# A change to a kernel

A Trainium2 kernel in raw Bass. Each change is traced through the code before it is run; then its result is given, and at the end why.

## The inputs

The reference program's inputs, by name, type and shape:

~~~text
x: float32 [8, 128, 512]
ctx_4096: float32 [8, 128, 512]
L0_attn_w_in: float32 [1284, 512]
L0_attn_conv_w: float32 [768, 4]
L0_attn_conv_b: float32 [768]
L0_attn_A_log: float32 [4]
L0_attn_D: float32 [4]
L0_attn_dt_bias: float32 [4]
L0_attn_w_out: float32 [512, 512]
L0_attn_ln1_w: float32 [512]
L0_attn_ln2_w: float32 [512]
L0_attn_gate_w: float32 [1792, 512]
L0_attn_up_w: float32 [1792, 512]
L0_attn_down_w: float32 [512, 1792]
L0_ffn_W_up: float32 [512, 512]
L0_ffn_gate_w: float32 [4, 512]
L0_ffn_expert_bias: float32 [4]
L0_ffn_lora_A: float32 [4, 8, 512]
L0_ffn_lora_B: float32 [4, 512, 8]
~~~

## The kernel

This version passes the check below. Parts that the changes do not touch are left out, as marked.

~~~python
from contextlib import ExitStack
import concourse.bass as bass
from concourse import mybir
F32 = mybir.dt.float32
F32R = mybir.dt.float32r
BF16 = mybir.dt.bfloat16
ALU = mybir.AluOpType
ACT = mybir.ActivationFunctionType
AX = mybir.AxisListType
LN_EXP = "natural_log_exp_and_others"
P = 128
D = 512
DC = D // P
B = 8
L = 128
TOK = B * L
HALF = TOK // 2
HB = B // 2
H = 4
INTER = 1792
NM = INTER // P
E = 4
RANK = 8
EPS = 1e-5
FUTURE = 1e30
CH = 1024
N_IN = 11
N_CONV = 6
IN_CHUNKS = (N_IN + 1) // 2
OUT_CHUNK = IN_CHUNKS
GU_CHUNK = OUT_CHUNK + 2
LOOP_CHUNK = GU_CHUNK + 2
RAW = 3
SEGS = ((0, 8), (8, 10), (10, 12), (12, 14))
END_SEGS = ((0, 8), (8, 9), (9, 10), (10, 11), (11, 14))
IN_ORDER = ((0, 0), (1, 0), (0, 1), (1, 1)) + tuple((m, hf) for m in range(2, N_IN) for hf in range(2))
N_CONST = 11
def raw_slot(n):
    return (n - LOOP_CHUNK) % RAW
def build(nc, x, ctx, ctxT, wstream, conv_w, conv_b, a_log, d_skip, dt_bias, ln1_w, ln2_w,
          gate_lora, expert_bias, lora_b, out):
    es = ExitStack()
    with es:
        def sb(name, shape, dt=F32):
            return es.enter_context(nc.sbuf_tensor(name, shape, dt))
        def sem(name):
            return es.enter_context(nc.semaphore(name))
# ... lines 48 to 52 left out
        wdS_t = sb("wdS", [P, 2 * NM * D], F32R)
        wdS = wdS_t[:, :].rearrange("p (s n) -> p s n", s=2)
# ... lines 55 to 57 left out
        big = sb("big", [P, NM * TOK])
        raw = sb("raw", [P, RAW, CH])
        tmp = sb("tmp", [P, 7 * D])
        szT = big[:, 0:4096].rearrange("p (h t) -> p h t", h=H)
        lb = big[0:3 * E * RANK, 0:D]
        cT = big[:, 4096:8192].rearrange("p (h t) -> p h t", h=H)
        xT = big[:, 8192:9216]
        bT = big[:, 9216:10240]
        dI = big[:, 10240:10752].rearrange("p (h q) -> p h q", h=H)
        dec = big[:, 10752:11776].rearrange("p (b h q) -> p b h q", b=2, h=H)
        negcs = big[0:H, 11776:12800]
        spare = big[:, 12800:13312].bitcast(BF16)
        sq_out = spare[:, 0:D]
        future = spare[:, D:2 * D].rearrange("p (h q) -> p h q", h=H)
        ln1r = big[:, 13312:13824]
        ln2r = big[:, 13824:14336]
        hid = big[:, :].rearrange("p (t n) -> p t n", t=B)
        hn = tmp[:, 0:1024].rearrange("p (b n) -> p b n", b=2)
        acc = tmp[:, 1024:2048].rearrange("p (b n) -> p b n", b=2)
        dt_row = tmp[0:H, 2048:3072]
        sel = tmp[0:H, 3072:3584].rearrange("p (h q) -> p h q", h=H)
        u1 = tmp[:, 0:512]
        u2 = tmp[:, 512:1536].rearrange("p (b n) -> p b n", b=2)
        u3 = tmp[:, 1536:2048]
        qT = tmp[:, 2048:2560]
        u_last = qT
        x2T = tmp[:, 2560:3072]
        ex = tmp[:, 3072:3200]
        exT = tmp[:, 3200:3328]
        zm = tmp[:, 3328:3456]
        stats = tmp[:, 3456:3474].rearrange("p (k s) -> p k s", k=3)
        lg = tmp[:, 3488:3488 + 3 * E].rearrange("p (k e) -> p k e", k=3)
        idle = dec[:, 0, 0:2, :].bitcast(BF16)
        xb = sb("xb", [P, 2, P + 2 * H])
        ident = sb("ident", [P, P])
        identb = sb("identb", [P, P], BF16)
        ones = sb("ones", [H, P])
        small = sb("small", [P, 23])
        epsc = small[:, 0:1]
        onec = small[:, 1:2]
        cw = sb("cw", [P, N_CONV, 4])
        cb = sb("cb", [P, N_CONV])
        dsk = small[:, 5:5 + H]
        dtb = small[0:H, 2:3]
        alog = small[0:H, 3:4]
        expa = small[0:H, 4:5]
        ga = sb("ga", [P, DC, E + E * RANK])
        zmT = sb("zmT", [3 * E * RANK, P], F32R)
        lbS = sb("lbS", [3 * E * RANK, D], F32R)
        eb = sb("eb", [P, E])
        codes = sb("codes", [P, E])
        ssq = sb("ssq", [P, 2, B])
        rst = sb("rst", [P, 2, B])
        mv = small[:, 17:23].rearrange("p (k s) -> p k s", k=3)
        lrs = small[:, 9:12]
        sm = small[:, 12:15]
        gm = small[:, 15:17]
        bank = [es.enter_context(nc.psum_tensor(f"bank{i}", [P, D], F32)) for i in range(8)]
# ... lines 116 to 121 left out
        pool_setup = sem("pool_setup")
        zm_clear = sem("zm_clear")
        vec_setup = sem("vec_setup")
        idle_ok = sem("idle_ok")
        expa_ok = sem("expa_ok")
        w_hi = sem("w_hi")
        w_lo = sem("w_lo")
        ring_lo = sem("ring_lo")
        sq1, lr1, rs1, hn1 = sem("sq1"), sem("lr1"), sem("rs1"), sem("hn1")
        hT_ps, hT_hi, hT_lo = sem("hT_ps"), sem("hT_hi"), sem("hT_lo")
        ip_done, ip_used, z_done = sem("ip_done"), sem("ip_used"), sem("z_done")
        sp_step, sp_exp, sp_ln = sem("sp_step"), sem("sp_exp"), sem("sp_ln")
        dt_ok, a_ok, cs_ok = sem("dt_ok"), sem("a_ok"), sem("cs_ok")
        cv_init, cv_tap, cv_done = sem("cv_init"), sem("cv_tap"), sem("cv_done")
        s1_done, xb_ok, dec_exp = sem("s1_done"), sem("xb_ok"), sem("dec_exp")
        att_ok, attd_ok, y_ps, y_gated = sem("att_ok"), sem("attd_ok"), sem("y_ps"), sem("y_gated")
        y_hi, y_lo = sem("y_hi"), sem("y_lo")
        op_done, h_ok, hx_ok = sem("op_done"), sem("h_ok"), sem("hx_ok")
        sq2, lr2, rs2, hn2 = sem("sq2"), sem("lr2"), sem("rs2"), sem("hn2")
        h2_ps, h2_hi, h2_lo = sem("h2_ps"), sem("h2_hi"), sem("h2_lo")
        gu_done, sg_ok, hid_ok = sem("gu_done"), sem("sg_ok"), sem("hid_ok")
        lb_ok = sem("lb_ok")
        hid_hi, hid_lo, down_ps = sem("hid_hi"), sem("hid_lo"), sem("down_ps")
# ... lines 145 to 151 left out
        block = es.enter_context(nc.Block())
        def tok(b):
            return bass.ts(b, L)
        def token_cols(t, part):
            return colsT[:, t // HB, part, :, bass.ts(t % HB, P)]
        def half(hf):
            return bass.ts(hf, HALF)
        def blocks(ap):
            return ap.rearrange("p (c q) -> p c q", c=DC)
        def context(t):
            return (big[:, bass.ds(t * (NM * P), D)], big[:, bass.ds(t * (NM * P) + D, D)])
        @block.sync
        def _(sp):
            def load_chunk(n):
                sp.dma_start(raw[:, raw_slot(n), :], wstream[n]).then_inc(raw_in[raw_slot(n)], 16)
            for t in range(2):
                sp.dma_start(rows[:, t, :], x[t]).then_inc(x_in[t], 16)
            sp.dma_start(ln1r, ln1_w.partition_broadcast(P)).then_inc(ln1_in, 16)
            for t in range(2, HB):
                sp.dma_start(rows[:, t, :], x[t]).then_inc(x_in[t], 16)
            load_chunk(0)
            for dst, src in ((alog[:, :], a_log), (dtb[:, :], dt_bias), (cw[:, :, :], conv_w),
                             (cb[:, :], conv_b), (dsk[:, :], d_skip.partition_broadcast(P)),
                             (ln2r, ln2_w.partition_broadcast(P)), (ga[:, :, :], gate_lora),
                             *((lb[bass.ts(i, E * RANK), :], lora_b) for i in range(3)),
                             (eb[:, :], expert_bias.partition_broadcast(P))):
                sp.dma_start(dst, src).then_inc(const_in, 16)
            for t in range(HB, B):
                sp.dma_start(rows[:, t, :], x[t]).then_inc(x_in[t], 16)
            load_chunk(1)
            load_chunk(2)
            for n in range(RAW, LOOP_CHUNK):
                sp.wait_ge(w_lo, n - RAW + 1)
                load_chunk(n)
            for i in range(RAW):
                sp.wait_ge(w_lo, LOOP_CHUNK + i - RAW + 1)
                load_chunk(LOOP_CHUNK + i)
            with sp.Fori(1, NM // 2) as j:
                chunks = [sp.snap(3 * j + (LOOP_CHUNK + i)) for i in range(RAW)]
                for i in range(RAW):
                    if i == 0:
                        sp.wait_ge(w_lo, j + LOOP_CHUNK)
                    else:
                        sp.wait_ge(ring_lo, 2 * j + (i - 2))
                    sp.dma_start(raw[:, i, :], wstream[bass.ds(chunks[i], 1)]
                                 .rearrange("a p n -> (a p) n")).then_inc(raw_in[i], 16)
            for t in range(B):
                sp.wait_ge(hid_lo, t + 1)
                if t >= 2:
                    sp.wait_ge(ctx_in[t % 2], 32 * (t // 2))
                keyT, key = context(t)
                sp.dma_start(keyT, ctxT[t]).then_inc(ctx_in[t % 2], 16)
                sp.dma_start(key, ctx[t]).then_inc(ctx_in[t % 2], 16)
            sp.wait_ge(stored, 16 * B)
        @block.gpsimd
        def _(pool):
            pool.memset(ident[:, :], 0.0).then_inc(pool_setup, 1)
            pool.memset(sel, 1.0).then_inc(pool_setup, 1)
            pool.wait_ge(pool_setup, 2)
            pool.affine_select(out=ident[:, :], in_=ident[:, :], compare_op=ALU.not_equal, fill=1.0,
                               base=0, pattern=[[-1, P]], channel_multiplier=1).then_inc(pool_setup, 1)
            pool.affine_select(out=sel, in_=sel, compare_op=ALU.is_equal, fill=0.0,
                               base=0, pattern=[[-1, H], [0, P]], channel_multiplier=1).then_inc(pool_setup, 1)
            pool.memset(future, 0.0).then_inc(pool_setup, 1)
            pool.wait_ge(pool_setup, 5)
            pool.tensor_copy(identb[:, :], ident[:, :]).then_inc(pool_setup, 1)
            pool.affine_select(out=future, in_=future, compare_op=ALU.is_ge, fill=FUTURE, base=0,
                               pattern=[[0, H], [1, L]], channel_multiplier=-1).then_inc(pool_setup, 1)
            for e in range(E):
                mm = pool.memset(codes[:, e:e + 1], float(E - e))
            mm.then_inc(pool_setup, 1)
            def lo_part(n, dst, hi):
                pool.wait_ge(w_hi, n + 1)
                pool.tensor_tensor(dst, raw[:, raw_slot(n), :], hi.bitcast(F32), ALU.subtract).then_inc(w_lo, 1)
            for n in range(IN_CHUNKS):
                lo_part(n, ringS[:, n % 2, 1, :], ringS[:, n % 2, 0, :])
                if n == 0:
                    pool.wait_ge(const_in, 16 * N_CONST)
                    pool.tensor_copy(lbS[:, :], lb[:, :]).then_inc(lb_ok, 1)
                    pool.wait_ge(lb_ok, 1)
                    third = slice(2 * E * RANK, 3 * E * RANK)
                    pool.tensor_tensor(lbS[third, :], lb[third, :], lbS[third, :].bitcast(F32), ALU.subtract) \
                        .then_inc(lb_ok, 1)
                    pool.wait_ge(lb_ok, 2)
            def skip(b):
                d = dec[:, b % 2, :, :]
                if b == 0:
                    pool.wait_ge(vec_setup, 2)
                pool.wait_ge(att_ok, H * (b + 1))
                pool.tensor_tensor(d, d, dI, ALU.add).then_inc(attd_ok, 1)
            def residual(b):
                pool.wait_ge(h_ok, b + 1)
                pool.tensor_tensor(rows[:, b, :], rows[:, b, :], acc[:, b % 2, :], ALU.add).then_inc(hx_ok, 1)
            skip(0)
            skip(1)
            for i in range(2):
                lo_part(OUT_CHUNK + i, wdS[:, 1, bass.ts(i, CH)], wdS[:, 0, bass.ts(i, CH)])
            for b in range(B + 1):
                if b + 2 < B:
                    skip(b + 2)
                if b >= 1:
                    residual(b - 1)
                if b == 4:
                    for i in range(2):
                        lo_part(GU_CHUNK + i, ringS[:, i, 1, :], ringS[:, i, 0, :])
            pool.memset(zm, 0.0).then_inc(zm_clear, 1)
            with pool.Fori(0, NM // 2) as j:
                pool.wait_ge(w_hi, 3 * j + (LOOP_CHUNK + 1))
                pool.tensor_tensor(wdS_t[:, bass.ds(j * CH + NM * D, CH)], raw[:, 0, :],
                                   wdS_t[:, bass.ds(j * CH, CH)].bitcast(F32), ALU.subtract).then_inc(w_lo, 1)
        N_DVE_IP = 2 + 2 * N_CONV
        IN_BANK = [2 + n % 6 if n <= N_DVE_IP else (7, 2, 3, 4)[(n - N_DVE_IP - 1) % 4] for n in range(2 * N_IN)]
        def conv_product(i):
            return IN_ORDER.index((1 + i // 2, i % 2))
        def three_pass(pe, ps, a_hi, a_lo, b_hi, b_lo, first, last):
            pe.matmul(ps, a_hi, b_lo, start=first, stop=False)
            pe.matmul(ps, a_hi, b_hi, start=False, stop=False)
            return pe.matmul(ps, a_lo, b_hi, start=False, stop=last)
        @block.tensor
        def _(pe):
            def turn_h(t):
                pe.wait_ge(hn1, t + 1)
                if t >= 2:
                    pe.wait_ge(hT_lo, t - 1)
                for c in range(DC):
                    mm = pe.transpose(bank[t % 2][:, bass.ts(c, P)], hn[:, t % 2, bass.ts(c, P)], ident[:, :])
                mm.then_inc(hT_ps, 1)
            def in_proj(n, parts=1, part=0):
                m, hf = IN_ORDER[n]
                width = HALF // parts
                pe.wait_ge(w_lo, m // 2 + 1)
                pe.wait_ge(hT_lo, HB * hf + (part + 1) * HB // parts)
                for before in range(n - 1, -1, -1):
                    if IN_BANK[before] == IN_BANK[n]:
# ... lines 286 to 290 left out
                w = ringS[:, (m // 2) % 2, :, bass.ts(m % 2, D)]
                q = bass.ts(part, width)
                for c in range(DC):
                    mm = three_pass(pe, bank[IN_BANK[n]][:, bass.ts(part, width)], w[:, 0, bass.ts(c, P)],
                                    w[:, 1, bass.ts(c, P)], colsT[:, hf, 0, c, q], colsT[:, hf, 1, c, q],
                                    c == 0, c == DC - 1)
                if part == parts - 1:
                    mm.then_inc(ip_done, 1)
            def scores_of(b):
                pe.wait_ge(cs_ok, b + 1)
                if b >= 2:
                    pe.wait_ge(dec_exp, H * (b - 1))
                pe.matmul(bank[b % 2][:, :], identb[:, :], future, start=True, stop=False)
                for h in range(H):
                    pe.matmul(bank[b % 2][:, bass.ts(h, L)], sel[:, h, :], negcs[:, tok(b)],
                              start=False, stop=(h == H - 1))
                pe.wait_ge(cv_done, 2 * N_CONV - 1 + b // HB)
                if b == 0:
                    pe.wait_ge(ip_used, N_DVE_IP)
                else:
                    pe.wait_ge(xb_ok, b)
                pe.transpose(bank[5][:, 0:P], xT[:, tok(b)], ident[:, :])
                pe.transpose(bank[5][:, P:P + H], negcs[:, tok(b)], ident[0:H, 0:H])
                pe.transpose(bank[5][:, P + H:P + 2 * H], dt_row[:, tok(b)], ident[0:H, 0:H])
                if b >= 1:
                    pe.wait_ge(att_ok, H * b)
                pe.matmul(bank[6][:, :], bT[:, tok(b)], cT[:, :, tok(b)], start=True, stop=True).then_inc(s1_done, 1)
            def y_of(b):
                pe.wait_ge(attd_ok, b + 1)
                pe.wait_ge(xb_ok, b + 1)
                if b >= 1:
                    pe.wait_ge(y_gated, b)
                else:
                    pe.wait_ge(z_done, 6)
                pe.matmul(bank[7][:, :], xb[:, b % 2, 0:P], dec[:, b % 2, :, :], start=True, stop=True) \
                    .then_inc(y_ps, 1)
# ... lines 327 to 338 left out
            def turn_h2(b, bk):
                pe.wait_ge(hn2, b + 1)
                if b >= 1:
                    pe.wait_ge(h2_lo, b if bk == 4 else B - 2)
                for c in range(DC):
                    mm = pe.transpose(bank[bk][:, bass.ts(c, P)], acc[:, b % 2, bass.ts(c, P)], ident[:, :])
                mm.then_inc(h2_ps, 1)
            def gate_up(par, hf, parts=(0, 1)):
                for g in parts:
                    for c in range(DC):
                        col = g * D + c * P
                        mm = three_pass(pe, bank[4 * par + 2 * hf + g][:, :],
                                        ringS[:, par, 0, col:col + P], ringS[:, par, 1, col:col + P],
                                        colsT[:, hf, 0, c, :], colsT[:, hf, 1, c, :], c == 0, c == DC - 1)
                if g == 1:
                    mm.then_inc(gu_done, 1)
            def keep_warm(count, bk, weights, values):
                for _ in range(count):
                    pe.matmul(bank[bk][:, :], weights, values, start=True, stop=True)
            zeros = (7, idle[:, 0, 0:P], idle)
            WARM = (4, 4, 2, 2, 2)
            pe.wait_ge(idle_ok, 1)
            keep_warm(12, *zeros)
            pe.wait_ge(pool_setup, 8)
            turn_h(0)
            turn_h(1)
            keep_warm(WARM[0], *zeros)
            turn_h(2)
            keep_warm(WARM[1], *zeros)
            in_proj(0, 2, 0)
            turn_h(3)
            in_proj(1, 2, 0)
            keep_warm(WARM[2], *zeros)
# ... lines 372 to 388 left out
            for b in range(B + 1):
# ... lines 390 to 393 left out
                if b == B - 1:
                    pe.wait_ge(w_lo, LOOP_CHUNK)
                    pe.wait_ge(h2_lo, HB)
                    gate_up(0, 0, (0,))
                if b == B:
# ... lines 399 to 432 left out
            def turn_x1(t):
                pe.wait_ge(ln_out[0], t + 1)
                for c in range(DC):
                    mm = pe.transpose(bank[2][:, bass.ts(c, P)], u1[:, bass.ts(c, P)], ident[:, :])
                mm.then_inc(q_ps, 1)
            def attend(t, par):
                pe.wait_ge(q_ok, t + 1)
                pe.wait_ge(ctx_in[par], 16 * (t + 2 - par))
                keyT, _ = context(t)
                for c in range(DC):
                    mm = pe.matmul(bank[4][:, 0:P], qT[:, bass.ts(c, P)], blocks(keyT)[:, c, :],
                                   start=(c == 0), stop=(c == DC - 1))
                mm.then_inc(sc_ps, 1)
            def turn_ex(t):
                pe.wait_ge(ex_ok, t + 1)
                pe.transpose(bank[4][:, P:2 * P], ex, ident[:, :]).then_inc(exT_ps, 1)
            def mix(t):
                pe.wait_ge(exT_ok, t + 1)
                _, key = context(t)
                pe.matmul(bank[5][:, :], exT, key, start=True, stop=True).then_inc(pv_ps, 1)
            def turn_x2(t, par):
                pe.wait_ge(ln_out[1], t + 1)
                for c in range(DC):
                    mm = pe.transpose(bank[3][:, bass.ts(c, P)], u2[:, par, bass.ts(c, P)], ident[:, :])
                mm.then_inc(x2_ps, 1)
            def route(t, bk=7):
                pe.wait_ge(x2_ok, t + 1)
                for c in range(DC):
                    mm = pe.matmul(bank[bk][:, 0:E + E * RANK], x2T[:, bass.ts(c, P)], ga[:, c, :],
                                   start=(c == 0), stop=(c == DC - 1))
                mm.then_inc(route_ps, 1)
# ... lines 464 to 474 left out
            def turn_z(t):
                pe.wait_ge(zm_ok, t + 1)
                pe.transpose(bank[7][:, P:2 * P], zm, ident[:, :]).then_inc(zmT_ps, 1)
            def lora(t, bk=6):
                pe.wait_ge(zmT_ok, t + 1)
                pe.matmul(bank[bk][:, :], zmT[:, :], lbS[:, :], start=False, stop=True).then_inc(ffn_ps, 1)
# ... lines 481 to 545 left out
        def _(act):
            def hi_part(n, dst):
                landed = sum(raw_slot(i) == raw_slot(n) for i in range(n + 1))
                act.wait_ge(raw_in[raw_slot(n)], 16 * landed)
                act.activation(dst, raw[:, raw_slot(n), :], ACT.Copy).then_inc(w_hi, 1)
            def ring_hi(n):
                if n >= 2:
                    act.wait_ge(ip_done, 4 * (n - 1))
                hi_part(n, ringS[:, n % 2, 0, :])
            def squares(i, t, src, squared):
                act.activation(sq_out, src, ACT.Square, accum_out=ssq[:, i, t:t + 1]).then_inc(squared, 1)
            def rms(i, t0, t1, squared, logged, done):
                r = rst[:, i, t0:t1]
                act.wait_ge(squared, t1)
                act.activation(r, ssq[:, i, t0:t1], ACT.Ln, bias=epsc[:, :], scale=1.0 / D).then_inc(logged, t1 - t0)
                act.wait_ge(logged, t1)
                act.activation(r, r, ACT.Exp, scale=-0.5).then_inc(done, t1 - t0)
            def norm1(t0, t1):
                for t in range(t0, t1):
                    act.wait_ge(x_in[t], 16)
                    if t:
                        act.wait_ge(sq1, t)
                    squares(0, t, rows[:, t, :], sq1)
                if t0 == 0:
                    act.wait_ge(vec_setup, 1)
                rms(0, t0, t1, sq1, lr1, rs1)
            def hi_of_hT(t):
                act.wait_ge(hT_ps, t + 1)
                act.activation(token_cols(t, 0), blocks(bank[t % 2][:, :]), ACT.Copy).then_inc(hT_hi, 1)
            def softplus(hf):
                v = negcs[:, half(hf)]
                act.wait_ge(sp_step, 3 * (hf + 1))
                act.activation(v, v, ACT.Exp).then_inc(sp_exp, 1)
                act.wait_ge(sp_exp, hf + 1)
                act.activation(v, v, ACT.Ln, bias=onec[0:H, :]).then_inc(sp_ln, 1)
            def conv_last_tap(i):
                m, n = i // 2, conv_product(i)
                act.wait_ge(ip_done, n + 1)
                if i >= 2:
                    act.wait_ge(cv_done, i - 1)
                act.activation(acc[:, i % 2, :], bank[IN_BANK[n]][:, :], ACT.Identity,
                               bias=cb[:, m:m + 1], scale=cw[:, m, 3:4]).then_inc(cv_init, 1)
            def conv_silu(i):
                m, hf = i // 2, i % 2
                act.wait_ge(cv_tap, 3 * (i + 1))
                dst = xT[:, half(hf)] if m == 0 else bT[:, half(hf)] if m == 1 else cT[:, m - 2, half(hf)]
                act.activation(dst, acc[:, i % 2, :], ACT.Silu).then_inc(cv_done, 1)
            def z_silu(i):
                n = N_DVE_IP + i
                act.wait_ge(ip_done, n + 1)
                if i == 0:
                    act.wait_ge(lb_ok, 2)
                act.activation(szT[:, i // 2, half(i % 2)], bank[IN_BANK[n]][:, :], ACT.Silu).then_inc(z_done, 1)
            def decay(b):
                act.wait_ge(s1_done, b + 1)
                if b >= 2:
                    act.wait_ge(y_ps, b - 1)
                act.activation(xb[:, b % 2, :], bank[5][:, 0:P + 2 * H], ACT.Copy).then_inc(xb_ok, 1)
                act.wait_ge(xb_ok, b + 1)
                for h in range(H):
                    act.activation(dec[:, b % 2, h, :], bank[b % 2][:, bass.ts(h, L)], ACT.Exp,
                                   bias=xb[:, b % 2, P + h:P + h + 1], scale=-1.0).then_inc(dec_exp, 1)
            def hi_of_y(b):
                act.wait_ge(y_gated, b + 1)
                act.activation(token_cols(b, 0), blocks(hn[:, b % 2, :]), ACT.Copy).then_inc(y_hi, 1)
            def norm2(b):
                act.wait_ge(h_ok, b + 1)
                squares(1, b, acc[:, b % 2, :], sq2)
                rms(1, b, b + 1, sq2, lr2, rs2)
            def hi_of_h2(b, bk):
                act.wait_ge(h2_ps, b + 1)
                act.activation(token_cols(b, 0), blocks(bank[bk][:, :]), ACT.Copy).then_inc(h2_hi, 1)
            act.preload_act_table_set(LN_EXP)
            norm1(0, 2)
# ... lines 620 to 631 left out
            act.wait_ge(const_in, 16 * N_CONST)
            act.activation(expa[:, :], alog[:, :], ACT.Exp).then_inc(expa_ok, 1)
            softplus(0)
            softplus(1)
# ... lines 636 to 667 left out
            def sg(v, par, hf, first_use):
                act.wait_ge(gu_done, v + 1)
                if not first_use:
                    act.wait_ge(hid_ok, v - 1)
                act.activation(hn[:, par, :], bank[4 * par + 2 * hf][:, :], ACT.Silu).then_inc(sg_ok, 1)
            landed = [sum(raw_slot(n) == i for n in range(LOOP_CHUNK)) for i in range(RAW)]
            def loop_hi(j, i, dst):
                act.wait_ge(raw_in[i], 16 * j + 16 * (landed[i] + 1))
                act.activation(dst, raw[:, i, :], ACT.Copy).then_inc(w_hi, 1)
            def pair(j, first_use, last=False):
                sg(4 * j, 0, 0, first_use)
                sg(4 * j + 1, 1, 0, first_use)
                loop_hi(j, 0, wdS_t[:, bass.ds(j * CH, CH)])
                if last:
                    act.wait_ge(hid_ok, 2 * NM - 2)
                    act.activation(hidS[:, 0, 0, :], big[:, 0:NM * P], ACT.Copy).then_inc(hid_hi, 1)
                sg(4 * j + 2, 0, 1, False)
                loop_hi(j, 1, ringS[:, 0, 0, :])
                sg(4 * j + 3, 1, 1, False)
# ... lines 687 to 693 left out
            def split_hid(t, par, first_use=False):
                if not first_use:
                    act.wait_ge(down_ps, t - 1)
                act.activation(hidS[:, par, 0, :], big[:, bass.ds(t * (NM * P), NM * P)], ACT.Copy) \
                    .then_inc(hid_hi, 1)
            def rstd(i, t, slot=None):
                k = i if slot is None else slot
                act.wait_ge(ln_mv[i], t + 1)
                act.activation(lrs[:, k:k + 1], mv[:, k, 1:2], ACT.Ln, bias=epsc[:, :]).then_inc(ln_log[i], 1)
                act.wait_ge(ln_log[i], t + 1)
                act.activation(lrs[:, k:k + 1], lrs[:, k:k + 1], ACT.Exp, scale=-0.5).then_inc(ln_rs[i], 1)
            def store(t, u=u3):
                act.wait_ge(ln_out[2], t + 1)
                act.dma_start(out[bass.ds(t, 1)].rearrange("a p n -> (a p) n"), u).then_inc(stored, 16)
            def copy_q(t):
                act.wait_ge(q_ps, t + 1)
                act.activation(qT, bank[2][:, :], ACT.Copy).then_inc(q_ok, 1)
            def copy_x2(t):
                act.wait_ge(x2_ps, t + 1)
                act.activation(x2T, bank[3][:, :], ACT.Copy).then_inc(x2_ok, 1)
            def exp_scores(t):
                act.wait_ge(mx_ok, t + 1)
                act.activation(ex, bank[4][:, 0:P], ACT.Exp, bias=sm[:, 0:1], accum_out=sm[:, 1:2]) \
                    .then_inc(ex_ok, 1)
                act.wait_ge(exT_ps, t + 1)
                act.activation(exT, bank[4][:, P:2 * P], ACT.Copy).then_inc(exT_ok, 1)
            def copy_z(t):
                act.wait_ge(zmT_ps, t + 1)
                act.activation(zmT[:, :], bank[7][0:3 * E * RANK, P:2 * P], ACT.Copy).then_inc(zmT_ok, 1)
            def tail(t, par, a=True, f=True, g=True, split=True, first_split=False):
                if a:
                    rstd(0, t - 1)
# ... lines 726 to 768 left out
            rstd(2, last - 1)
            rstd(2, last, slot=0)
            store(last - 1, u1)
            store(last, u_last)
        @block.vector
        def _(v):
            v.memset(epsc[:, :], EPS)
            v.memset(idle, 0.0).then_inc(idle_ok, 1)
            v.memset(ones[:, :], 1.0)
            v.memset(onec[:, :], 1.0).then_inc(vec_setup, 1)
            def norm1(t):
                v.wait_ge(rs1, t + 1)
                if t == 0:
                    v.wait_ge(ln1_in, 16)
                if t >= 2:
                    v.wait_ge(hT_ps, t - 1)
                v.scalar_tensor_tensor(out=hn[:, t % 2, :], in0=rows[:, t, :], scalar=rst[:, 0, t:t + 1],
                                       in1=ln1r, op0=ALU.mult, op1=ALU.mult).then_inc(hn1, 1)
            def low(t, src, hi_ready, done):
                v.wait_ge(hi_ready, t + 1)
                v.tensor_tensor(token_cols(t, 1), blocks(src), token_cols(t, 0).bitcast(F32),
                                ALU.subtract).then_inc(done, 1)
            def low1(t):
                low(t, bank[t % 2][:, :], hT_hi, hT_lo)
            for t0 in (0, HB):
                norm1(t0)
                for t in range(t0 + 1, t0 + HB):
                    norm1(t)
                    low1(t - 1)
                low1(t0 + HB - 1)
            def softplus_in(hf):
                n = IN_ORDER.index((0, hf))
                dst, n_ps = negcs[:, half(hf)], bank[IN_BANK[n]][0:H, :]
                v.wait_ge(ip_done, n + 1)
                if hf == 0:
                    v.wait_ge(const_in, 16 * N_CONST)
                v.tensor_scalar(dt_row[:, half(hf)], n_ps, dtb[:, 0:1], 0.0, ALU.add, ALU.max).then_inc(sp_step, 1)
                v.tensor_scalar(dst, n_ps, dtb[:, 0:1], None, ALU.add).then_inc(sp_step, 1)
                v.wait_ge(sp_step, 3 * hf + 2)
                v.scalar_tensor_tensor(out=dst, in0=dst, scalar=-1.0, in1=dst, op0=ALU.mult, op1=ALU.min) \
                    .then_inc(sp_step, 1)
                v.sem_inc(ip_used, 1)
            def time_steps(hf):
                h_ = half(hf)
                v.wait_ge(sp_ln, hf + 1)
                v.tensor_tensor(dt_row[:, h_], dt_row[:, h_], negcs[:, h_], ALU.add).then_inc(dt_ok, 1)
                v.wait_ge(dt_ok, hf + 1)
                v.wait_ge(expa_ok, 1)
                v.tensor_scalar(negcs[:, h_], dt_row[:, h_], expa[:, 0:1], None, ALU.mult).then_inc(a_ok, 1)
                v.wait_ge(a_ok, hf + 1)
                for b in range(HB * hf, HB * (hf + 1)):
                    v.tensor_tensor_scan(negcs[:, tok(b)], ones[:, :], negcs[:, tok(b)], 0.0,
                                         ALU.mult, ALU.add).then_inc(cs_ok, 1)
            def conv_taps(i):
                m = i // 2
                src = bank[IN_BANK[conv_product(i)]][:, :].rearrange("p (b q) -> p b q", b=HB)
                dst = acc[:, i % 2, :].rearrange("p (b q) -> p b q", b=HB)
                v.wait_ge(cv_init, i + 1)
                for s in range(1, 4):
                    if s > 1:
                        v.wait_ge(cv_tap, 3 * i + s - 1)
                    v.scalar_tensor_tensor(out=dst[:, :, s:L], in0=src[:, :, 0:L - s],
                                           scalar=cw[:, m, 3 - s:4 - s], in1=dst[:, :, s:L],
                                           op0=ALU.mult, op1=ALU.add).then_inc(cv_tap, 1)
                v.wait_ge(cv_tap, 3 * i + 3)
                v.sem_inc(ip_used, 1)
            softplus_in(0)
            conv_taps(0)
            softplus_in(1)
            conv_taps(1)
            for i in range(2, 2 * N_CONV):
                conv_taps(i)
            time_steps(0)
            v.wait_ge(pool_setup, 8)
            for h in range(H):
                mm = v.tensor_scalar(dI[:, h, :], ident[:, :], dsk[:, h:h + 1], None, ALU.mult)
            mm.then_inc(vec_setup, 1)
            time_steps(1)
            def att(b):
                v.wait_ge(dec_exp, H * (b + 1))
                for h in range(H):
                    v.scalar_tensor_tensor(out=dec[:, b % 2, h, :], in0=bank[6][:, bass.ts(h, L)],
                                           scalar=xb[:, b % 2, P + H + h:P + H + h + 1],
                                           in1=dec[:, b % 2, h, :], op0=ALU.mult, op1=ALU.mult).then_inc(att_ok, 1)
            def gate_y(b):
                v.wait_ge(y_ps, b + 1)
                if b == 0:
                    v.wait_ge(z_done, 2 * H)
                v.tensor_tensor(blocks(hn[:, b % 2, :]), blocks(bank[7][:, :]), szT[:, :, tok(b)], ALU.mult) \
                    .then_inc(y_gated, 1)
            def add_h(b):
                v.wait_ge(op_done, b + 1)
                if b >= 2:
                    v.wait_ge(h2_ps, b - 1)
                v.tensor_tensor(acc[:, b % 2, :], bank[2 + b % 2][:, :], rows[:, b, :], ALU.add).then_inc(h_ok, 1)
            def norm2(b):
                v.wait_ge(rs2, b + 1)
                v.wait_ge(hx_ok, b + 1)
                v.scalar_tensor_tensor(out=acc[:, b % 2, :], in0=acc[:, b % 2, :], scalar=rst[:, 1, b:b + 1],
                                       in1=ln2r, op0=ALU.mult, op1=ALU.mult).then_inc(hn2, 1)
            att(0)
            att(1)
# ... lines 871 to 885 left out
            def hidden(n, m, par, hf):
                dst = hid[:, HB * hf:HB * (hf + 1), bass.ds(m * P, P)]
                v.wait_ge(sg_ok, n + 1)
                v.tensor_tensor(dst, blocks(hn[:, par, :]), blocks(bank[4 * par + 2 * hf + 1][:, :]), ALU.mult) \
                    .then_inc(hid_ok, 1)
            def ring_low(j, par):
                v.wait_ge(w_hi, 3 * j + (LOOP_CHUNK + par + 2))
                v.tensor_tensor(ringS[:, par, 1, :], raw[:, par + 1, :], ringS[:, par, 0, :].bitcast(F32),
                                ALU.subtract).then_inc(ring_lo, 1)
            def pair(j, last=False):
                hidden(4 * j, 2 * j, 0, 0)
                hidden(4 * j + 1, 2 * j + 1, 1, 0)
                if last:
                    v.wait_ge(hid_hi, 1)
                    v.tensor_tensor(hidS[:, 0, 1, :], big[:, 0:NM * P], hidS[:, 0, 0, :].bitcast(F32),
                                    ALU.subtract).then_inc(hid_lo, 1)
                hidden(4 * j + 2, 2 * j, 0, 1)
                ring_low(j, 0)
                hidden(4 * j + 3, 2 * j + 1, 1, 1)
# ... lines 905 to 909 left out
            def split_hid(t, par):
                v.wait_ge(hid_hi, t + 1)
                v.tensor_tensor(hidS[:, par, 1, :], big[:, bass.ds(t * (NM * P), NM * P)],
                                hidS[:, par, 0, :].bitcast(F32), ALU.subtract).then_inc(hid_lo, 1)
            def moments(i, t, u, slot=None):
                k = i if slot is None else slot
                v.wait_ge(ln_u[i], t + 1)
                v.bn_stats(stats[:, k, :], u).then_inc(ln_st[i], 1)
                v.wait_ge(ln_st[i], t + 1)
                v.bn_aggr(mv[:, k, :], stats[:, k, :]).then_inc(ln_mv[i], 1)
            def normed(i, t, u, slot=None):
                k = i if slot is None else slot
                v.wait_ge(ln_rs[i], t + 1)
                v.tensor_scalar(u, u, mv[:, k, 0:1], lrs[:, k:k + 1], ALU.subtract, ALU.mult).then_inc(ln_out[i], 1)
            def route(t, bk=7):
                v.wait_ge(route_ps, t + 1)
                v.tensor_tensor(lg[:, 0, :], bank[bk][:, 0:E], eb[:, :], ALU.add).then_inc(lg_step, 1)
                v.wait_ge(lg_step, 5 * t + 1)
                v.tensor_reduce(gm[:, 0:1], lg[:, 0, :], AX.X, ALU.max).then_inc(lg_step, 1)
                v.wait_ge(lg_step, 5 * t + 2)
                v.scalar_tensor_tensor(out=lg[:, 1, :], in0=lg[:, 0, :], scalar=gm[:, 0:1], in1=codes[:, :],
                                       op0=ALU.is_equal, op1=ALU.mult).then_inc(lg_step, 1)
                v.wait_ge(lg_step, 5 * t + 3)
                v.tensor_reduce(gm[:, 1:2], lg[:, 1, :], AX.X, ALU.max).then_inc(lg_step, 1)
                v.wait_ge(lg_step, 5 * t + 4)
                v.tensor_scalar(lg[:, 2, :], lg[:, 1, :], gm[:, 1:2], None, ALU.is_equal).then_inc(lg_step, 1)
                v.wait_ge(lg_step, 5 * t + 5)
                er = E * RANK
                z = zm[:, 3 * er:4 * er]
                v.tensor_tensor(z.rearrange("p (e r) -> p e r", e=E),
                                bank[bk][:, E:E + er].rearrange("p (e r) -> p e r", e=E),
                                lg[:, 2, :].unsqueeze(2).broadcast_to([P, E, RANK]), ALU.mult).then_inc(z_step, 1)
                v.wait_ge(z_step, 2 * t + 1)
                v.tensor_copy(zm[:, 0:4 * er].rearrange("p (a b r) -> p a b r", a=2, b=2)[:, :, 0, :].bitcast(F32R),
# ... lines 944 to 946 left out
            def add_mlp(t, par):
                v.wait_ge(down_ps, t + 1)
                v.tensor_tensor(u1, bank[par][:, :], rows[:, bass.ds(t, 1), :].rearrange("p a n -> p (a n)"),
                                ALU.add).then_inc(ln_u[0], 1)
            def add_ffn(t, par, u=u3, bk=6, stored_tiles=None):
                v.wait_ge(ffn_ps, t + 1)
                if stored_tiles is not None:
                    v.wait_ge(stored, 16 * stored_tiles)
                v.tensor_tensor(u, bank[bk][:, :], u2[:, par, :], ALU.add).then_inc(ln_u[2], 1)
            def split_x2(t):
                v.wait_ge(x2_ok, t + 1)
                src = x2T.rearrange("p (b n) -> p b n", b=2)
                v.tensor_copy(x2S[:, :, 0, :], src).then_inc(x2_hi, 1)
                v.wait_ge(x2_hi, t + 1)
                v.tensor_tensor(x2S[:, :, 1, :], src, x2S[:, :, 0, :].bitcast(F32), ALU.subtract).then_inc(x2_lo, 1)
            def row_max(t):
                v.wait_ge(sc_ps, t + 1)
                v.tensor_reduce(sm[:, 0:1], bank[4][:, 0:P], AX.X, ALU.max, negate=True).then_inc(mx_ok, 1)
            def add_attention(t, par):
                v.wait_ge(ex_ok, t + 1)
                v.reciprocal(sm[:, 2:3], sm[:, 1:2]).then_inc(rinv_ok, 1)
                v.wait_ge(rinv_ok, t + 1)
                v.wait_ge(pv_ps, t + 1)
                v.scalar_tensor_tensor(out=u2[:, par, :], in0=bank[5][:, :], scalar=sm[:, 2:3], in1=u1,
                                       op0=ALU.mult, op1=ALU.add).then_inc(ln_u[1], 1)
            def tail(t, par, a=True, f=True, g=True, split=True, first_g=False):
                if a:
                    add_mlp(t - 1, 1 - par)
# ... lines 975 to 1036 left out
def kernel(**inputs):
    import numpy as np
    from concourse import bacc
    from concourse.bass_utils import run_bass_kernel_spmd
    get = {k.replace("L0_", ""): np.asarray(v) for k, v in inputs.items()}
    def stationary(wT):
        return wT.reshape(DC, P, -1, P).transpose(2, 1, 0, 3).reshape(-1, P, D)
    w_inT = get["attn_w_in"].T
    inner = H * P
    dt_block = np.zeros((D, P), w_inT.dtype)
    dt_block[:, 0:H] = w_inT[:, 2 * inner + 2 * P:]
    in_blocks = stationary(np.concatenate([dt_block, w_inT[:, inner:2 * inner + 2 * P], w_inT[:, 0:inner],
                                           np.zeros((D, P), w_inT.dtype)], axis=1))
    gate, up = (stationary(get[k].T) for k in ("attn_gate_w", "attn_up_w"))
    def pairs(blocks):
        return blocks.reshape(-1, 2, P, D).transpose(0, 2, 1, 3).reshape(-1, P, CH)
    w_in = pairs(in_blocks)
    w_gu = np.concatenate([gate, up], axis=2)
    w_out, w_down, w_base = (pairs(get[k].T.reshape(-1, P, D)) for k in ("attn_w_out", "attn_down_w", "ffn_W_up"))
    ring = np.concatenate([w_gu, w_base])
    loop = [c for j in range(NM // 2) for c in (w_down[j], ring[2 * j + 2], ring[2 * j + 3])]
    wstream = np.concatenate([w_in, w_out, ring[0:2], np.stack(loop)])
    gate_lora = np.concatenate([get["ffn_gate_w"], get["ffn_lora_A"].reshape(E * RANK, D)]).T
    ctx = get["ctx_4096"]
    ins = {
        "x": get["x"], "ctx": ctx,
        "ctxT": ctx.transpose(0, 2, 1).reshape(B, DC, P, L).transpose(0, 2, 1, 3).reshape(B, P, D),
        "wstream": wstream,
        "conv_w": get["attn_conv_w"].reshape(N_CONV, P, 4).transpose(1, 0, 2),
        "conv_b": get["attn_conv_b"].reshape(N_CONV, P).T,
        "a_log": get["attn_A_log"].reshape(H, 1), "d_skip": get["attn_D"],
        "dt_bias": get["attn_dt_bias"].reshape(H, 1), "ln1_w": get["attn_ln1_w"], "ln2_w": get["attn_ln2_w"],
        "gate_lora": gate_lora.reshape(DC, P, -1).transpose(1, 0, 2), "expert_bias": get["ffn_expert_bias"],
        "lora_b": get["ffn_lora_B"].transpose(0, 2, 1).reshape(E * RANK, D),
    }
    nc = bacc.Bacc("TRN2", target_bir_lowering=False, num_devices=1)
    arrays, args = {}, []
    for name, a in ins.items():
        arrays[name] = np.ascontiguousarray(a)
        args.append(nc.dram_tensor(name, a.shape, F32, kind="ExternalInput").ap())
    args.append(nc.dram_tensor("out", (B, L, D), F32, kind="ExternalOutput").ap())
    build(nc, *args)
    r = run_bass_kernel_spmd(nc, [arrays], core_ids=[0])
    return r.results[0]["out"]
~~~

## The check

Each version is built for the chip and then run in the instruction-level simulator with its race detector on. The run must end, and the outputs must be finite and agree with the reference within bounds. A version can fail by a data race, a semaphore race, a deadlock, NaN or inf, wrong values, a read of memory that it has not written, or a refusal by the build. The simulator fills memory that was never written with NaN and refuses most reads of bytes that still belong to an earlier tile.

## Change 1, to the kernel above

~~~diff
--- before.py
+++ after.py
@@ -23,6 +23,8 @@
 RANK = 8
 EPS = 1e-5
 FUTURE = 1e30
+G = 32
+HG = G + H
 CH = 1024
 N_IN = 11
 N_CONV = 6
@@ -65,7 +67,11 @@
         bT = big[:, 9216:10240]
         dI = big[:, 10240:10752].rearrange("p (h q) -> p h q", h=H)
         dec = big[:, 10752:11776].rearrange("p (b h q) -> p b h q", b=2, h=H)
-        negcs = big[0:H, 11776:12800]
+        negcs = big[0:HG, 11776:12800]
+        xb = big[:, 13312:13312 + 2 * (P + HG)].rearrange("p (b n) -> p b n", b=2)
+        csS = wdS[0:HG, 0, 4096:5120].rearrange("p (b h q) -> p b h q", b=2, h=H)
+        csHi = wdS[0:HG, 1, 4096:5120]
+        onesR = wdS[0:HG, 0, 5120:5248]
         spare = big[:, 12800:13312].bitcast(BF16)
         sq_out = spare[:, 0:D]
         future = spare[:, D:2 * D].rearrange("p (h q) -> p h q", h=H)
@@ -74,8 +80,8 @@
         hid = big[:, :].rearrange("p (t n) -> p t n", t=B)
         hn = tmp[:, 0:1024].rearrange("p (b n) -> p b n", b=2)
         acc = tmp[:, 1024:2048].rearrange("p (b n) -> p b n", b=2)
-        dt_row = tmp[0:H, 2048:3072]
-        sel = tmp[0:H, 3072:3584].rearrange("p (h q) -> p h q", h=H)
+        dt_row = tmp[0:HG, 2048:3072]
+        sel = tmp[0:HG, 3072:3584].rearrange("p (h q) -> p h q", h=H)
         u1 = tmp[:, 0:512]
         u2 = tmp[:, 512:1536].rearrange("p (b n) -> p b n", b=2)
         u3 = tmp[:, 1536:2048]
@@ -88,19 +94,19 @@
         stats = tmp[:, 3456:3474].rearrange("p (k s) -> p k s", k=3)
         lg = tmp[:, 3488:3488 + 3 * E].rearrange("p (k e) -> p k e", k=3)
         idle = dec[:, 0, 0:2, :].bitcast(BF16)
-        xb = sb("xb", [P, 2, P + 2 * H])
         ident = sb("ident", [P, P])
         identb = sb("identb", [P, P], BF16)
-        ones = sb("ones", [H, P])
-        small = sb("small", [P, 23])
+        ones = sb("ones", [HG, P])
+        small = sb("small", [P, 24])
         epsc = small[:, 0:1]
         onec = small[:, 1:2]
         cw = sb("cw", [P, N_CONV, 4])
         cb = sb("cb", [P, N_CONV])
         dsk = small[:, 5:5 + H]
-        dtb = small[0:H, 2:3]
-        alog = small[0:H, 3:4]
-        expa = small[0:H, 4:5]
+        dtb = small[0:HG, 2:3]
+        alog = small[0:HG, 3:4]
+        expa = small[0:HG, 4:5]
+        minus_lo = small[0:HG, 23:24]
         ga = sb("ga", [P, DC, E + E * RANK])
         zmT = sb("zmT", [3 * E * RANK, P], F32R)
         lbS = sb("lbS", [3 * E * RANK, D], F32R)
@@ -132,6 +138,7 @@
         ip_done, ip_used, z_done = sem("ip_done"), sem("ip_used"), sem("z_done")
         sp_step, sp_exp, sp_ln = sem("sp_step"), sem("sp_exp"), sem("sp_ln")
         dt_ok, a_ok, cs_ok = sem("dt_ok"), sem("a_ok"), sem("cs_ok")
+        cs_hi, cs_split, cs_row, cs_spread = sem("cs_hi"), sem("cs_split"), sem("cs_row"), sem("cs_spread")
         cv_init, cv_tap, cv_done = sem("cv_init"), sem("cv_tap"), sem("cv_done")
         s1_done, xb_ok, dec_exp = sem("s1_done"), sem("xb_ok"), sem("dec_exp")
         att_ok, attd_ok, y_ps, y_gated = sem("att_ok"), sem("attd_ok"), sem("y_ps"), sem("y_gated")
@@ -206,12 +213,11 @@
         @block.gpsimd
         def _(pool):
             pool.memset(ident[:, :], 0.0).then_inc(pool_setup, 1)
-            pool.memset(sel, 1.0).then_inc(pool_setup, 1)
+            pool.memset(minus_lo, 0.0).then_inc(pool_setup, 1)
             pool.wait_ge(pool_setup, 2)
             pool.affine_select(out=ident[:, :], in_=ident[:, :], compare_op=ALU.not_equal, fill=1.0,
                                base=0, pattern=[[-1, P]], channel_multiplier=1).then_inc(pool_setup, 1)
-            pool.affine_select(out=sel, in_=sel, compare_op=ALU.is_equal, fill=0.0,
-                               base=0, pattern=[[-1, H], [0, P]], channel_multiplier=1).then_inc(pool_setup, 1)
+            pool.memset(minus_lo[G:HG, :], -1.0).then_inc(pool_setup, 1)
             pool.memset(future, 0.0).then_inc(pool_setup, 1)
             pool.wait_ge(pool_setup, 5)
             pool.tensor_copy(identb[:, :], ident[:, :]).then_inc(pool_setup, 1)
@@ -242,13 +248,26 @@
             def residual(b):
                 pool.wait_ge(h_ok, b + 1)
                 pool.tensor_tensor(rows[:, b, :], rows[:, b, :], acc[:, b % 2, :], ALU.add).then_inc(hx_ok, 1)
+            def spread(b):
+                pool.wait_ge(cs_split, b // HB + 1)
+                if b == 0:
+                    pool.wait_ge(vec_setup, 2)
+                if b >= 2:
+                    pool.wait_ge(s1_done, b - 1)
+                pool.tensor_tensor(csS[:, b % 2, :, :], sel, negcs[:, tok(b)].unsqueeze(1).broadcast_to([HG, H, L]),
+                                   ALU.mult).then_inc(cs_spread, 1)
+            spread(0)
+            spread(1)
             skip(0)
+            spread(2)
             skip(1)
             for i in range(2):
                 lo_part(OUT_CHUNK + i, wdS[:, 1, bass.ts(i, CH)], wdS[:, 0, bass.ts(i, CH)])
             for b in range(B + 1):
                 if b + 2 < B:
                     skip(b + 2)
+                if b + 3 < B:
+                    spread(b + 3)
                 if b >= 1:
                     residual(b - 1)
                 if b == 4:
@@ -297,21 +316,19 @@
                 if part == parts - 1:
                     mm.then_inc(ip_done, 1)
             def scores_of(b):
-                pe.wait_ge(cs_ok, b + 1)
                 if b >= 2:
                     pe.wait_ge(dec_exp, H * (b - 1))
                 pe.matmul(bank[b % 2][:, :], identb[:, :], future, start=True, stop=False)
-                for h in range(H):
-                    pe.matmul(bank[b % 2][:, bass.ts(h, L)], sel[:, h, :], negcs[:, tok(b)],
-                              start=False, stop=(h == H - 1))
+                pe.wait_ge(cs_spread, b + 1)
+                pe.matmul(bank[b % 2][:, :], onesR, csS[:, b % 2, :, :], start=False, stop=True)
                 pe.wait_ge(cv_done, 2 * N_CONV - 1 + b // HB)
                 if b == 0:
                     pe.wait_ge(ip_used, N_DVE_IP)
                 else:
                     pe.wait_ge(xb_ok, b)
                 pe.transpose(bank[5][:, 0:P], xT[:, tok(b)], ident[:, :])
-                pe.transpose(bank[5][:, P:P + H], negcs[:, tok(b)], ident[0:H, 0:H])
-                pe.transpose(bank[5][:, P + H:P + 2 * H], dt_row[:, tok(b)], ident[0:H, 0:H])
+                pe.wait_ge(cs_row, b // HB + 1)
+                pe.transpose(bank[5][:, P:P + HG], dt_row[:, tok(b)], ident[0:HG, 0:HG])
                 if b >= 1:
                     pe.wait_ge(att_ok, H * b)
                 pe.matmul(bank[6][:, :], bT[:, tok(b)], cT[:, :, tok(b)], start=True, stop=True).then_inc(s1_done, 1)
@@ -577,7 +594,7 @@
                 act.wait_ge(sp_step, 3 * (hf + 1))
                 act.activation(v, v, ACT.Exp).then_inc(sp_exp, 1)
                 act.wait_ge(sp_exp, hf + 1)
-                act.activation(v, v, ACT.Ln, bias=onec[0:H, :]).then_inc(sp_ln, 1)
+                act.activation(v, v, ACT.Ln, bias=onec[0:HG, :]).then_inc(sp_ln, 1)
             def conv_last_tap(i):
                 m, n = i // 2, conv_product(i)
                 act.wait_ge(ip_done, n + 1)
@@ -600,11 +617,11 @@
                 act.wait_ge(s1_done, b + 1)
                 if b >= 2:
                     act.wait_ge(y_ps, b - 1)
-                act.activation(xb[:, b % 2, :], bank[5][:, 0:P + 2 * H], ACT.Copy).then_inc(xb_ok, 1)
+                act.activation(xb[:, b % 2, :], bank[5][:, 0:P + HG], ACT.Copy).then_inc(xb_ok, 1)
                 act.wait_ge(xb_ok, b + 1)
                 for h in range(H):
                     act.activation(dec[:, b % 2, h, :], bank[b % 2][:, bass.ts(h, L)], ACT.Exp,
-                                   bias=xb[:, b % 2, P + h:P + h + 1], scale=-1.0).then_inc(dec_exp, 1)
+                                   bias=xb[:, b % 2, P + G + h:P + G + h + 1], scale=-1.0).then_inc(dec_exp, 1)
             def hi_of_y(b):
                 act.wait_ge(y_gated, b + 1)
                 act.activation(token_cols(b, 0), blocks(hn[:, b % 2, :]), ACT.Copy).then_inc(y_hi, 1)
@@ -798,7 +815,7 @@
                 low1(t0 + HB - 1)
             def softplus_in(hf):
                 n = IN_ORDER.index((0, hf))
-                dst, n_ps = negcs[:, half(hf)], bank[IN_BANK[n]][0:H, :]
+                dst, n_ps = negcs[:, half(hf)], bank[IN_BANK[n]][0:HG, :]
                 v.wait_ge(ip_done, n + 1)
                 if hf == 0:
                     v.wait_ge(const_in, 16 * N_CONST)
@@ -819,6 +836,13 @@
                 for b in range(HB * hf, HB * (hf + 1)):
                     v.tensor_tensor_scan(negcs[:, tok(b)], ones[:, :], negcs[:, tok(b)], 0.0,
                                          ALU.mult, ALU.add).then_inc(cs_ok, 1)
+                v.wait_ge(cs_ok, HB * (hf + 1))
+                v.tensor_copy(csHi[:, h_], negcs[:, h_]).then_inc(cs_hi, 1)
+                v.tensor_copy(dt_row[G:HG, h_], negcs[G:HG, h_]).then_inc(cs_row, 1)
+                v.wait_ge(cs_hi, hf + 1)
+                v.wait_ge(cs_row, hf + 1)
+                v.scalar_tensor_tensor(out=negcs[:, h_], in0=csHi[:, h_].bitcast(F32), scalar=minus_lo, in1=negcs[:, h_],
+                                       op0=ALU.mult, op1=ALU.add).then_inc(cs_split, 1)
             def conv_taps(i):
                 m = i // 2
                 src = bank[IN_BANK[conv_product(i)]][:, :].rearrange("p (b q) -> p b q", b=HB)
@@ -840,6 +864,11 @@
                 conv_taps(i)
             time_steps(0)
             v.wait_ge(pool_setup, 8)
+            v.tensor_copy(onesR, ones[:, :])
+            for rows_ in (slice(0, G), slice(G, HG)):
+                at = rows_.start
+                v.tensor_copy(sel[rows_, :, :], ident[rows_, at:at + H].unsqueeze(2)
+                              .broadcast_to([rows_.stop - at, H, L]))
             for h in range(H):
                 mm = v.tensor_scalar(dI[:, h, :], ident[:, :], dsk[:, h:h + 1], None, ALU.mult)
             mm.then_inc(vec_setup, 1)
@@ -848,7 +877,7 @@
                 v.wait_ge(dec_exp, H * (b + 1))
                 for h in range(H):
                     v.scalar_tensor_tensor(out=dec[:, b % 2, h, :], in0=bank[6][:, bass.ts(h, L)],
-                                           scalar=xb[:, b % 2, P + H + h:P + H + h + 1],
+                                           scalar=xb[:, b % 2, P + h:P + h + 1],
                                            in1=dec[:, b % 2, h, :], op0=ALU.mult, op1=ALU.mult).then_inc(att_ok, 1)
             def gate_y(b):
                 v.wait_ge(y_ps, b + 1)
@@ -1044,7 +1073,7 @@
     w_inT = get["attn_w_in"].T
     inner = H * P
     dt_block = np.zeros((D, P), w_inT.dtype)
-    dt_block[:, 0:H] = w_inT[:, 2 * inner + 2 * P:]
+    dt_block[:, 0:H] = dt_block[:, G:HG] = w_inT[:, 2 * inner + 2 * P:]
     in_blocks = stationary(np.concatenate([dt_block, w_inT[:, inner:2 * inner + 2 * P], w_inT[:, 0:inner],
                                            np.zeros((D, P), w_inT.dtype)], axis=1))
     gate, up = (stationary(get[k].T) for k in ("attn_gate_w", "attn_up_w"))
@@ -1064,11 +1093,15 @@
         "wstream": wstream,
         "conv_w": get["attn_conv_w"].reshape(N_CONV, P, 4).transpose(1, 0, 2),
         "conv_b": get["attn_conv_b"].reshape(N_CONV, P).T,
-        "a_log": get["attn_A_log"].reshape(H, 1), "d_skip": get["attn_D"],
-        "dt_bias": get["attn_dt_bias"].reshape(H, 1), "ln1_w": get["attn_ln1_w"], "ln2_w": get["attn_ln2_w"],
+        "a_log": get["attn_A_log"], "d_skip": get["attn_D"],
+        "dt_bias": get["attn_dt_bias"], "ln1_w": get["attn_ln1_w"], "ln2_w": get["attn_ln2_w"],
         "gate_lora": gate_lora.reshape(DC, P, -1).transpose(1, 0, 2), "expert_bias": get["ffn_expert_bias"],
         "lora_b": get["ffn_lora_B"].transpose(0, 2, 1).reshape(E * RANK, D),
     }
+    def two_groups(a):
+        return np.concatenate([a, np.zeros(G - H, a.dtype), a]).reshape(HG, 1)
+    for name in ("a_log", "dt_bias"):
+        ins[name] = two_groups(ins[name])
     nc = bacc.Bacc("TRN2", target_bir_lowering=False, num_devices=1)
     arrays, args = {}, []
     for name, a in ins.items():
~~~

### Trace

1. Hunks in order.
- Constants `G = 32`, `HG = 36`.
- `negcs` grows to 36 partitions. `xb` moves into `big[:, 13312:13640]`. New views `csS`, `csHi`, `onesR` on the F32R tensor `wdS`.
- `dt_row`, `sel` grow to 36 partitions.
- `sb("xb")` removed; `ones`, `dtb`, `alog`, `expa` grow to 36 rows; `small` gains column 23, `minus_lo`.
- Semaphores `cs_hi`, `cs_split`, `cs_row`, `cs_spread`.
- Pool setup: two `sel` instructions replaced by two memsets of `minus_lo`.
- Pool `spread(b)` writes `csS`; calls interleaved with `skip`.
- `scores_of`: the `cs_ok` wait goes, one matmul `onesR` x `csS` into `bank[b % 2]`, one transpose of 36 rows into `bank[5][:, 128:164]`.
- ScalarE: Ln bias on 36 rows, `decay` copies 164 columns, bias column `P + G + h`.
- VectorE: `softplus_in` on 36 rows, `time_steps` splits into hi and lo, `onesR` and `sel` built, `att` scalar column `P + h`.
- Host: `dt_block`, `a_log`, `dt_bias` duplicated at rows 32..35.

2. Does `xb` collide with something live in `big`? It spans 2 x 164 = 328 columns, 13312..13639, inside `ln1r` (13312..13823) and short of `ln2r` (13824). The last reader of `ln1r` is VectorE `norm1(7)`, which increments `hn1`; `turn_h` waits `hn1`. The first writer, `decay(0)`, waits `s1_done >= 1`, and `scores_of(0)` waits `cs_spread >= 1`, behind `cs_split`, behind `ip_done`, behind `hT_lo`, whose `low1` ops come after `hT_ps` and `hn1`. `time_steps(0)` also follows `softplus_in(1)`, which needs `hT_lo >= 8`. The chain covers `norm1(7)`. Later `hidden` writes `hid[:, 7, ...]` (columns 12544..14335) over `xb`, after `gu_done`; `y_of(7)` and `att(7)` lie upstream of that through `y_gated` and `h2_lo`.

3. Do the `wdS` views collide with weights? One side holds 14 x 512 = 7168 columns. `w_out` takes 0..2047 of each side. The down chunks take `j * CH`: j = 4 covers 4096..5119 (`csS` on side 0, `csHi` on side 1), j = 5 covers 5120..6143 (`onesR`). `loop_hi(4, 0, ...)` runs after `sg(16)` waited `gu_done >= 17`, which is TensorE work issued after `scores_of(7)`; the Trainium skill, TensorE page, states that matmuls start and complete in program order. The Pool lo write waits `w_hi`. Both overwrites come after the last use.

4. `pool_setup` count. Increments: ident memset 1, `minus_lo` memset 2, select 3, `minus_lo[G:HG]` memset 4, future memset 5, copy 6, select 7, codes 8. The total stays 8, and `wait_ge(pool_setup, 2)` separates the two `minus_lo` writes.

5. Is `minus_lo` read in order with its write? The new `scalar_tensor_tensor` in `time_steps(0)` takes `scalar=minus_lo`. In the VectorE stream the lines read `time_steps(0)` and then `v.wait_ge(pool_setup, 8)`: the direct wait comes after the first read. An indirect order is needed. TensorE executes `pe.wait_ge(pool_setup, 8)` before `turn_h(0)`; `turn_h` increments `hT_ps`, and VectorE `norm1(2)` waits `hT_ps >= 1`; `softplus_in(0)` also waits `ip_done >= 1`. A value of 8 needs all eight increments, the `-1.0` memset's among them. So both memsets are complete before VectorE reaches `time_steps(0)`; the TensorE wait orders the read.

6. Unwritten rows. PSUM rows 4..31 of in_proj block 0 are written by a 128-column stationary with zero weights, so they hold 0. `dtb` and `alog` arrive as (36, 1) with zeros in the gap, still 11 constant DMAs. Rows 4..31 give softplus(0) = ln 2, `expa` = 1, finite sums. `ones`, `onec` and `expa` are written through their names and cover 36 rows. `small[:, 23]` touches neither `mv` (17..22) nor `gm`. No NaN enters.

7. `time_steps` tail, hf = 0 then 1. `cs_ok >= 4` (8) precedes both copies. `cs_hi >= 1` (2) and `cs_row >= 1` (2) precede the in-place write of `negcs`, so both reads finish first. The write to `dt_row[32:36]` follows its reader, the `tensor_scalar` behind `a_ok`. All SBUF inputs of the split start at partition 0; the row copy has a single input at partition 32, same as its output. Result: rows 0..3 = cs + 0 x hi = cs, rows 32..35 = cs − hi. Half 1 of `negcs` is written by ScalarE softplus on columns 512..1023, disjoint from half 0.

8. `sel` and `onesR`. `sel[0:32]` = `ident[0:32, 0:4]` broadcast: 1 where p = h. `sel[32:36]` = `ident[32:36, 32:36]`: 1 where p − 32 = h. Neither copy carries an increment. `spread(0)` waits `vec_setup >= 2`, raised by the last `dI` op. The Trainium skill, PSUM page, gives VectorE a strict FIFO queue with updates firing on completion, and the printed `dI` loop and `epsc`/`ones` memsets are released by a later instruction's increment; whether an earlier write is counted complete by a later increment is the softest link. `ones` was memset before `vec_setup` 1, many waits earlier. `onesR` reaches TensorE through `vec_setup` 2, `spread(0)`, `cs_spread`. The old `sel` region `tmp[3072:3584]` is reused by `zm`, memset by Pool after the loop, after `residual(7)` waited `h_ok >= 8`.

9. `spread` slots. b = 0, 1: slots 0, 1, `cs_split >= 1`. b = 2: slot 0, waits `s1_done >= 1`, the last matmul of `scores_of(0)`, after its `csS` read. b = 4: `cs_split >= 2`, `s1_done >= 3`. b = 7: `s1_done >= 6`. Calls: 0, 1, 2, then loop b = 0..4 gives 3..7, eight increments. Both inputs start at partition 0, in SBUF.

10. Deadlock? Pool order: spread 0, 1, skip 0, spread 2, skip 1, two `lo_part`, then skip(b+2), spread(b+3), residual(b−1). `skip(2)` needs `att(2)`, hence `scores_of(2)` and `spread(2)`, already issued. `spread(b+3)` needs `scores_of(b+1)`, implied by `skip(b+1)` before it. `scores_of(b+3)` now waits on `skip(b+2)` indirectly, and on `residual(b−2)` earlier in Pool's queue, which needs out_proj(b−2). The TensorE call order is left out and is not guessed at; printed lines show no cycle. `time_steps(1)` waits on nothing from Pool.

11. Removed waits. `cs_ok >= b + 1` guarded `negcs` and `dt_row`. TensorE no longer reads `negcs`; `dt_row` is covered by `cs_row >= b // HB + 1`, downstream of `dt_ok`. The `future` matmul now starts earlier into banks 0 and 1; `IN_BANK` values are 2..7, and the last readers `low1(6)`, `low1(7)` are covered by in_proj's `hT_lo >= 8`.

12. Values. The matmul has K = 36, N = 4 x 128 = 512, one bank, `start=False` onto the `future` group that wrote all columns. Column (h, q) sums r(cs[h, q]) + r(cs − hi), with hi = r(cs), both F32R writes by the same kind of cast; about cs. If Pool and VectorE rounded differently the error would be one rounding step. `xb` column 128 + h is dt, column 160 + h is the unsplit cs, copied before the split: bias `P + G + h` and scalar `P + h` match. `bank[5]` columns 128..163 fit.

13. Weighing. No certain fault appears: overlays, counts and indices close. Possible faults in order: a build refusal of the 36-row F32R matmul or broadcast operands, on which the Trainium skill does not say; a race on `xb` over `ln1r` or on the unsignalled `sel` copies; a cycle in unprinted TensorE order. The riskiest new access is the `minus_lo` read ahead of VectorE's own wait, closed by `pe.wait_ge(pool_setup, 8)`. The forecast is a pass.

Verdict before the run: it passes the check (chance of passing: 66 in 100).

### Result

The version failed with a data race.

~~~text
RaceCondition: Serialization hazard (Pool instruction with Q7 core 2 writing SBUF partitions 32-47 then Pool instruction with Q7 core 0 writing SBUF partitions 32-47): the earlier instruction is Pool instruction #8 and engine Pool is only synchronized with Pool instructions through #6 when the current instruction issues; two Q7 cores both reading, or both writing, the same 16 SBUF partitions at the same time can corrupt data and hang the Pool engine (seen on trn2 hardware). Make the Pool engine wait for the earlier instruction's completion before it issues the current one.
Earlier instruction:
I-170 :  PL TensorScalarAffineSelect out=[dt.float32@ident_set:[[128, 128], [1, 128]]] in=[R[Pool_val_1065353216_171], dt.float32@ident_set:[[128, 128], [1, 128]]] base=0 pattern=[[-1, 128]] channel_multiplier=1 compare_op=AluOpType.not_equal fill_value=nan  update:S[pool_setup]++1
Current instruction:
I-173 :  PL Memset out=[dt.float32@small_set+791:[[24, 4], [1, 1]]] mode=Const constant=3212836864  update:S[pool_setup]++1
~~~

## Trying a fix

The message names two Pool writes to partitions 32-47 with no wait between them. The Q7 cores are counted from an operand's start partition. The `affine_select` over `ident[:, :]` starts at 0, so core 2 serves 32-47. The added `pool.memset(minus_lo[G:HG, :], -1.0)` starts at `G = 32`, so core 0 serves partitions 32-35. `pool.wait_ge(pool_setup, 2)` covers only the two opening memsets, not the select. The same slip follows: `pool.memset(future, 0.0)` starts at 0 and puts core 2 on those partitions behind the offset memset, also without a wait. A repair has to end both overlaps. Waits would be needed on both sides; an instruction starting at partition 0 cures both. An `affine_select` over all of `minus_lo` keeps 0 where 31 - p >= 0 and fills -1 on rows 32-35.

~~~diff
--- before.py
+++ after.py
@@ -218,5 +218,6 @@
             pool.affine_select(out=ident[:, :], in_=ident[:, :], compare_op=ALU.not_equal, fill=1.0,
                                base=0, pattern=[[-1, P]], channel_multiplier=1).then_inc(pool_setup, 1)
-            pool.memset(minus_lo[G:HG, :], -1.0).then_inc(pool_setup, 1)
+            pool.affine_select(out=minus_lo, in_=minus_lo, compare_op=ALU.is_ge, fill=-1.0,
+                               base=G - 1, pattern=[[0, 1]], channel_multiplier=-1).then_inc(pool_setup, 1)
             pool.memset(future, 0.0).then_inc(pool_setup, 1)
             pool.wait_ge(pool_setup, 5)
~~~

Every Pool setup instruction now starts at partition 0, so each core stays on its own 16 partitions. The select reads the zeros behind `pool_setup >= 2`, and the total remains 8. The later `lbS[third, :]` operation keeps its waits on both sides. New risks are the one-element pattern and the 36-row select; larger is a second fault in the F32R views, `xb` overlay or left-out TensorE order. None shows in the printed lines, so a pass is likelier. Chance of passing: 80 in 100.

The patched version passed the check.

The run confirms that the check passes once the offset memset is gone; the patched version was not run on a chip. The patch cures the fault: no printed Pool setup instruction starts off partition 0 any more, and no wait or count changed. It gives up nothing of the change. No run tested the `pool.memset(future, 0.0)` pairing alone, so that second overlap is not proven. No other printed place needs mending.

## Why change 1 failed

The deciding rule comes from the message: two Q7 cores may not both read, or both write, the same 16 partitions at once, even in different tensors. The Trainium skill, GPSIMD Engine Reference, says that consecutive Pool instructions are no barrier between cores.

Before the change, every setup instruction started at partition 0, so none needed a fence for this.

On chip harm, the message reports corruption and hangs seen on trn2; this pair is not run there.

The trace in hindsight. Step 4 stood on the faulty line and closed with "`wait_ge(pool_setup, 2)` separates the two `minus_lo` writes". The count of 8 and that ordering are right, but the step compared the memset only with accesses to the same bytes. It counted the `affine_select` just before as "select 3" without asking which partitions it writes, though that wait does not cover it. Two printed facts pointed there. The replaced `sel` select began at partition 0, the new memset at `G = 32`. The only other printed Pool instruction off partition 0, on `lbS[third, :]`, has a wait on both sides.

Step 13 was therefore wrong to write "No certain fault appears", and it named the wrong access as riskiest; the `minus_lo` read of step 5 is ordered as traced, and the patch keeps that order. Its other suspects (`xb` over `ln1r`, the unsignalled `sel` copies, the 36-row F32R matmul, the left-out TensorE order) stand unchanged in the patched version, which settles the check only, not the chip.

To carry over. When a change adds a GpSimd compute instruction whose operand starts at another partition than its neighbours' operands, count the Q7 cores from each operand's start. Where a Pool instruction before or after it has a different core reading, or writing, the same 16 partitions as it does, even in another tensor, check that a wait for the earlier one's completion stands between them.
